# A change to a kernel

A Trainium2 kernel in Tile for eight cores. Each change is traced through the code before it is run; then its result is given, and at the end why.

## The inputs

From the reference program:

~~~python
kernel_name = 'mk_xattn_ffn_d1_seqx_r4_beda4d'
~~~

The reference program's inputs, by name, type and shape, before any split over the cores:

~~~text
x: bfloat16 [4, 512, 512]
ctx_1024: bfloat16 [4, 512, 256]
fside_BxSx2_0: bfloat16 [4, 512, 2]
L0_xattn_Wq: bfloat16 [512, 512]
L0_xattn_Wkv: bfloat16 [256, 1024]
L0_xattn_Wout: bfloat16 [512, 512]
L0_xattn_bout: bfloat16 [512]
L0_ffn_w1: bfloat16 [2048, 512]
L0_ffn_w2: bfloat16 [512, 2048]
L0_ffn_gamma: bfloat16 [512]
~~~

## The kernel

This version passes the check below.

~~~python
import ml_dtypes
import numpy as np
import concourse.bass as bass
import concourse.tile as tile
from concourse import mybir
from concourse.libnrt import PhysicalAddress, get_dma_mask_from_physical
F32 = mybir.dt.float32
F16 = mybir.dt.float16
BF = mybir.dt.bfloat16
ALU = mybir.AluOpType
ACT = mybir.ActivationFunctionType
AX = mybir.AxisListType
ENG = mybir.EngineType
MAGIC = 12582912.0
LIMIT = 240.0 * 240.0
GROUPS = [list(range(8))]
def input_shard_spec():
    b = ("core_a", "core_b")
    e = ("core_a", "core_b", "hbm")
    return {
        "x": (b, "hbm", None),
        "ctx_1024": (b, None, None),
        "fside_BxSx2_0": (b, None, None),
        "L0_ffn_w1": (e, None),
        "L0_ffn_w2": (None, e),
    }
def _consts():
    row = np.arange(128)
    dd = np.arange(16)
    freq = 10000.0 ** (-np.arange(4) / 4.0) / (2 * np.pi)
    fr = freq[(dd % 8) // 2]
    f32c = np.zeros((128, 80), np.float32)
    f32c[:, 56], f32c[:, 57] = 1e-5, 1e-11
    f32c[:, 0:16] = fr[None, :]
    f32c[:, 16:32] = 0.25
    f32c[:, 32:48] = np.where(dd % 2 == 0, 0.5, 0.0)[None, :]
    f32c[:, 48:56] = (row // 16)[:, None] == np.arange(8)[None, :]
    return np.eye(128).astype(ml_dtypes.bfloat16), f32c
def kernel(tc, ins, outs):
    nc = tc.nc
    x, ctx, pos = ins["x"], ins["ctx_1024"], ins["fside_BxSx2_0"]
    Wq, Wkv, Wout = ins["L0_xattn_Wq"], ins["L0_xattn_Wkv"], ins["L0_xattn_Wout"]
    bout, w1, w2, gamma = ins["L0_xattn_bout"], ins["L0_ffn_w1"], ins["L0_ffn_w2"], ins["L0_ffn_gamma"]
    out = outs[0]
    identc, f32c = _consts()
    identd = nc.inline_tensor(identc, name="identc")
    f32d = nc.inline_tensor(f32c, name="f32c")
    V, P, S, T = nc.vector, nc.gpsimd, nc.scalar, nc.tensor
    with (
        tc.tile_pool(name="sb", bufs=1) as sb,
        tc.tile_pool(name="wk", bufs=2) as wk,
        tc.psum_pool(name="psq", bufs=3) as psq,
        tc.psum_pool(name="psu", bufs=1) as psu,
        tc.psum_pool(name="psm", bufs=1) as psm,
        tc.manual_schedule(engines={ENG.Activation, ENG.Pool, ENG.SP}),
    ):
        def sbt(shape, dt, name):
            return sb.tile(shape, dt, name=name)
        once = {}
        def sb1(shape, dt, name):
            if name not in once:
                once[name] = sbt(shape, dt, name)
            return once[name]
        M = psm.tile([128, 512], F32, name="M")
        Ub = psu.tile([128, 512], F32, name="Ub")
        def mh(i, dt, n):
            return M[:, 256 * i : 256 * i + 256].bitcast(dt)[:, 0:n]
        ident = sbt([128, 128], BF, "ident")
        ident16 = sbt([128, 128], F16, "ident16")
        cst = sbt([128, 80], F32, "cst")
        pos6 = sbt([128, 6, 2], BF, "pos6")
        xt = sbt([128, 2, 512], BF, "xt")
        ct = sbt([128, 4, 256], BF, "ct")
        wq = sbt([128, 4, 512], BF, "wq")
        wk_ = sbt([128, 2, 512], BF, "wk_")
        wv = sbt([128, 2, 512], BF, "wv")
        wo = sbt([128, 4, 512], BF, "wo")
        w1s = sbt([128, 2, 512], BF, "w1s")
        w2s = sbt([128, 4, 256], BF, "w2s")
        gam = sbt([128, 512], BF, "gam")
        bo = sbt([1, 512], BF, "bo")
        wkvv = Wkv.rearrange("(c p) f -> p c f", p=128)
        wqv = Wq.rearrange("(c p) f -> p c f", p=128)
        pid = S.partition_id()
        S.dma_start(out=pos6[:, 4:6, :], in_=pos[0, bass.ds((pid % 2) * 256, 256), :].rearrange("(p t) c -> p t c", t=2))
        D = nc.sync.dma_start
        D(out=xt[:], in_=x[0].rearrange("(p t) f -> p t f", t=2))
        D(out=pos6[:, 0:4, :], in_=pos[0].rearrange("(p t) c -> p t c", t=4))
        D(out=cst[:], in_=f32d[:, :])
        D(out=ct[:], in_=ctx[0].rearrange("(p t) f -> p t f", t=4))
        D(out=ident[:], in_=identd[:, :])
        D(out=wk_[:, :, 0:256], in_=wkvv[:, :, 0:256])
        D(out=wq[:, :, 0:256], in_=wqv[:, :, 0:256])
        D(out=wv[:], in_=wkvv[:, :, 512:1024])
        D(out=wk_[:, :, 256:512], in_=wkvv[:, :, 256:512])
        D(out=wq[:, :, 256:512], in_=wqv[:, :, 256:512])
        D(out=w1s[:], in_=w1.rearrange("(c p) f -> p c f", p=128))
        D(out=w2s[:], in_=w2.rearrange("(c p) f -> p c f", p=128))
        D(out=wo[:], in_=Wout.rearrange("(c p) f -> p c f", p=128))
        D(out=bo[:], in_=bout[:].unsqueeze(0))
        D(out=gam[:], in_=gamma[:].partition_broadcast(128))
        one = sbt([128, 1], F32, "one")
        junk = sbt([128, 512], BF, "junk")
        vaug = sbt([128, 4, 32, 18], BF, "vaug")
        onesf = sbt([128, 128], F32, "onesf")
        ones1 = sbt([1, 128], BF, "ones1")
        maskb = sbt([128, 8, 128], BF, "maskb")
        warm = sbt([128, 512], BF, "warm")
        V.memset(warm[:], 0.0)
        V.memset(one[:], 0.0)
        V.memset(vaug[:, :, :, 16], 1.0)
        V.memset(ones1[:], 1.0)
        V.memset(onesf[:], 1.0)
        S.activation(junk[:, 0:1], one[:], ACT.Sin)
        tab = sbt([128, 6, 2, 16], F32, "tab")
        turns = sbt([128, 6, 2, 16], F32, "turns")
        rnd = sbt([128, 192], F32, "rnd")
        fr = cst[:, 0:16].rearrange("p (c j) -> p c j", c=2).unsqueeze(1).to_broadcast([128, 6, 2, 8])
        st = sbt([128, 6], F32, "st")
        mv = sbt([128, 2], F32, "mv")
        var = sbt([128, 2], F32, "var")
        sm1 = sbt([128, 1], F32, "sm1")
        nm1 = sbt([128, 1], F32, "nm1")
        xc = sbt([128, 2, 512], BF, "xc")
        rstd = sbt([128, 2], F32, "rstd")
        V.bn_stats(st[:], xt[:, 0, :])
        V.bn_aggr(mv[:], st[:])
        V.tensor_scalar(xc[:, 0, :], xt[:, 0, :], mv[:, 0:1], None, ALU.subtract)
        V.tensor_copy(var[:, 0:1], mv[:, 1:2])
        for s in range(2):
            V.tensor_tensor(turns[:, :, s, :].rearrange("p t (c j) -> p t c j", c=2),
                            pos6[:].unsqueeze(3).to_broadcast([128, 6, 2, 8]), fr, ALU.mult)
        tf = turns[:].rearrange("p t s d -> p t (s d)")
        V.tensor_tensor(tf, tf, cst[:, 16:48].unsqueeze(1).to_broadcast([128, 6, 32]), ALU.add)
        tf = turns[:].rearrange("p t s d -> p (t s d)")
        V.tensor_scalar(rnd[:], tf, MAGIC, MAGIC, ALU.add, ALU.subtract)
        V.tensor_tensor(rnd[:], tf, rnd[:], ALU.subtract)
        S.activation(junk[:], xt[:, 1, :], ACT.Copy, accum_out=sm1[:])
        S.activation(nm1[:], sm1[:], ACT.Copy, scale=-1.0 / 512)
        S.activation(xc[:, 1, :], xt[:, 1, :], ACT.Identity, bias=nm1[:])
        pw_ = psq.tile([128, 512], F32, name="pwarm", tag="L")
        for _ in range(8):
            T.matmul(pw_[:], lhsT=warm[:, 0:128], rhs=warm[:], start=True, stop=True)
        cT = sbt([128, 2, 512], BF, "cT")
        xT = sbt([128, 4, 256], BF, "xT")
        pc = psq.tile([128, 2, 512], BF, name="ptc", tag="L")
        for c in range(2):
            for t in range(4):
                T.transpose(pc[:, c, 128 * t : 128 * t + 128], ct[:, t, 128 * c : 128 * c + 128], ident[:])
        px = psq.tile([128, 2, 4, 128], BF, name="ptx", tag="L")
        for t in range(2):
            for c in range(4):
                T.transpose(px[:, t, c, :], xc[:, t, 128 * c : 128 * c + 128], ident[:])
        for c in range(2):
            S.copy(cT[:, c, :], pc[:, c, :])
        S.activation(tab[:].rearrange("p t s d -> p (t s d)"), rnd[:], ACT.Sin, scale=2 * np.pi)
        S.preload_act_table_set("natural_log_exp_and_others")
        for t in range(2):
            V.tensor_copy(xT[:, :, 128 * t : 128 * t + 128], px[:, t])
        lnv = sbt([128, 2], F32, "lnv")
        S.activation(junk[:], xc[:, 1, :], ACT.Square, scale=512.0**-0.5, accum_out=var[:, 1:2])
        S.activation(lnv[:], var[:], ACT.Ln, bias=cst[:, 56:57])
        S.activation(rstd[:], lnv[:], ACT.Exp, scale=-0.5)
        V.tensor_copy(maskb[:], cst[:, 48:56].unsqueeze(2).to_broadcast([128, 8, 128]))
        kTa = sbt([128, 4, 512], BF, "kTa")
        qma = sbt([128, 32, 256], BF, "qma")
        kT = [kTa[:, g, :] for g in range(4)]
        qm = [qma[:, 8 * g : 8 * g + 8, :] for g in range(4)]
        hold = {}
        tabk = tab[:, 0:4]
        tabq = sbt([128, 2, 2, 16], F32, "tabq")
        def rope(a, tb, nt, dst, nm, add=V):
            av_ = a.rearrange("p t (h d) -> p t h d", d=16)
            m1 = wk.tile([128, nt, 8, 16], BF, name="m1" + nm)
            m2 = wk.tile([128, nt, 8, 16], BF, name="m2" + nm)
            V.tensor_tensor(m1[:], av_, tb[:, :, 0, :].unsqueeze(2).to_broadcast([128, nt, 8, 16]), ALU.mult)
            for s in range(2):
                V.tensor_tensor(m2[:, :, :, s::2], av_[:, :, :, 1 - s :: 2],
                                tb[:, :, 1, s::2].unsqueeze(2).to_broadcast([128, nt, 8, 8]), ALU.mult)
            add.tensor_tensor(dst, m1[:].rearrange("p t h d -> p (t h d)"), m2[:].rearrange("p t h d -> p (t h d)"), ALU.add)
        def kpe(g, a=None):
            a = M[:].rearrange("p (t f) -> p t f", t=4) if a is None else a
            for t in range(4):
                for c in range(2):
                    T.matmul(a[:, t, :], lhsT=cT[:, c, 128 * t : 128 * t + 128], rhs=wk_[:, c, 128 * g : 128 * g + 128], start=c == 0, stop=c == 1)
            hold["ka", g] = a
            hold["k", g] = wk.tile([128, 512], BF, name="kr")
        def krope(g, lo=0, hi=4, add=V):
            rope(hold["ka", g][:, lo:hi, :], tabk[:, lo:hi], hi - lo, hold["k", g][:, 128 * lo : 128 * hi], f"k{hi - lo}", add)
        def ktr(g, E, lo=0, hi=4):
            pt = mh(0, BF, 512)
            for t in range(lo, hi):
                T.transpose(pt[:, 128 * t : 128 * t + 128], hold["k", g][:, 128 * t : 128 * t + 128], ident[:])
            E(kT[g][:, 128 * lo : 128 * hi], pt[:, 128 * lo : 128 * hi])
        def qpe(g, a=None):
            a = M[:, 256:512].rearrange("p (t f) -> p t f", t=2) if a is None else a
            for t in range(2):
                for c in range(4):
                    T.matmul(a[:, t, :], lhsT=xT[:, c, 128 * t : 128 * t + 128], rhs=wq[:, c, 128 * g : 128 * g + 128], start=c == 0, stop=c == 3)
            hold["qa", g] = a
            hold["q", g] = wk.tile([128, 256], BF, name="qr")
            hold["qT", g] = sbt([128, 256], BF, f"qT{g}")
        def qrope(g, lo=0, hi=2, add=V):
            rope(hold["qa", g][:, lo:hi, :], tabq[:, lo:hi], hi - lo, hold["q", g][:, 128 * lo : 128 * hi], f"q{hi - lo}", add)
        def qtr(g, E, lo=0, hi=2):
            pt = mh(1, BF, 256)
            for t in range(lo, hi):
                T.transpose(pt[:, 128 * t : 128 * t + 128], hold["q", g][:, 128 * t : 128 * t + 128], ident[:])
            E(hold["qT", g][:, 128 * lo : 128 * hi], pt[:, 128 * lo : 128 * hi])
        def mask(g, t, h0=0, h1=8):
            n = h1 - h0
            V.tensor_tensor(qm[g][:, h0:h1, 128 * t : 128 * t + 128],
                            hold["qT", g][:, 128 * t : 128 * t + 128].unsqueeze(1).to_broadcast([128, n, 128]),
                            maskb[:, h0:h1, :], ALU.mult)
        vps = {}
        def vpe(t2):
            a = psq.tile([128, 2, 512], F32, name="va", tag="L")
            for i in range(2):
                t = 2 * t2 + i
                for c in range(2):
                    T.matmul(a[:, i, :], lhsT=cT[:, c, 128 * t : 128 * t + 128], rhs=wv[:, c, :], start=c == 0, stop=c == 1)
                vps[t] = a[:, i, :]
        def vev(t, E):
            E(vaug[:, t, :, 0:16], vps[t].rearrange("p (h d) -> p h d", d=16))
        Lt, Pt, U = {}, {}, {}
        order = [(0, 0), (1, 0), (0, 1), (1, 1), (0, 2), (0, 3), (1, 2), (1, 3)]
        steps = [(t, g, kt) for t, g in order for kt in range(4)]
        def qk(s):
            t, g, kt = steps[s]
            L = psq.tile([128, 2, 512], F32, name="L")
            for i in range(2):
                T.matmul(L[:, i, :], lhsT=kT[g][:, 128 * kt : 128 * kt + 128],
                         rhs=qm[g][:, 4 * i : 4 * i + 4, 128 * t : 128 * t + 128], start=True, stop=True)
            Lt[s] = L
        def ex(s):
            p = wk.tile([128, 8, 128], BF, name="Pt", bufs=3)
            S.activation(p[:].rearrange("p h q -> p (h q)"), Lt[s][:].rearrange("p a b -> p (a b)"), ACT.Exp, scale=0.25)
            Pt[s] = p
        def av(s):
            t, g, kt = steps[s]
            if kt == 0:
                i = s // 4 % 2
                U[t, g] = Ub[:, 136 * i : 136 * i + 136].rearrange("p (h d) -> p h d", d=17)
            for h in range(8):
                T.matmul(U[t, g][:, h, :], lhsT=Pt[s][:, h, :], rhs=vaug[:, kt, 8 * g + h, 0:17],
                         start=(kt == 0 and h == 0), stop=kt == 3, skip_group_check=True)
        an = sbt([128, 2, 512], BF, "an")
        aT = sbt([128, 4, 256], BF, "aT")
        def norm(t, g):
            u = U[t, g]
            rc = wk.tile([128, 8], F32, name="rc")
            V.reciprocal(rc[:], u[:, :, 16])
            V.tensor_tensor(an[:, t, 128 * g : 128 * g + 128].rearrange("p (h d) -> p h d", d=16), u[:, :, 0:16],
                            rc[:].unsqueeze(2).to_broadcast([128, 8, 16]), ALU.mult)
        def atr(t, g0, g1, E):
            if g0 == 3:
                pt = Ub[:, 272:336].bitcast(BF).rearrange("p (g q) -> p g q", g=1)
            else:
                pt = mh(0, BF, 128 * (g1 - g0)).rearrange("p (g q) -> p g q", q=128)
            for g in range(g0, g1):
                T.transpose(pt[:, g - g0, :], an[:, t, 128 * g : 128 * g + 128], ident[:])
            E(aT[:, g0:g1, 128 * t : 128 * t + 128], pt)
        blk = sbt([128, 8], BF, "blk")
        V.tensor_copy(blk[:], cst[:, 48:56])
        sqk = sbt([128, 4, 512], BF, "sqk")
        sqq = sbt([128, 4, 256], BF, "sqq")
        flag = sbt([1, 1], mybir.dt.int32, "flag")
        def sq(g):
            P.tensor_tensor(sqk[:, g, :], kT[g], kT[g], ALU.mult)
            P.tensor_tensor(sqq[:, g, :], hold["qT", g][:], hold["qT", g][:], ALU.mult)
        def bound():
            mx = sbt([128, 2], BF, "mx")
            m2 = sbt([1, 2], F32, "mx2")
            for g in range(4):
                for t in range(6):
                    src = sqk[:, g, 128 * t : 128 * t + 128] if t < 4 else sqq[:, g, 128 * (t - 4) : 128 * (t - 3)]
                    o = 32 * t + 8 * g
                    T.matmul(M[:, o : o + 8], lhsT=src, rhs=blk[:], start=True, stop=True)
            V.tensor_reduce(mx[:, 0:1], M[:, 0:128], AX.X, ALU.max)
            V.tensor_reduce(mx[:, 1:2], M[:, 128:192], AX.X, ALU.max)
            pt = mh(0, BF, 256)
            for j in range(2):
                T.transpose(pt[0:1, 128 * j : 128 * j + 128], mx[:, j : j + 1], ident[:])
            V.tensor_reduce(m2[:], pt[0:1, :].rearrange("p (j q) -> p j q", j=2), AX.X, ALU.max)
            V.tensor_scalar(flag[:], m2[:, 0:1], m2[:, 1:2], LIMIT, ALU.mult, ALU.is_le)
        def with_max():
            with tc.For_i(0, 32, 1) as h:
                for t in range(2):
                    l = psq.tile([128, 512], F32, name="fl", tag="L")
                    T.matmul(l[:], lhsT=qma[:, bass.ds(h, 1), 128 * t : 128 * t + 128].rearrange("p o q -> p (o q)"),
                             rhs=kTa[:, bass.ds(h // 8, 1), :].rearrange("p o k -> p (o k)"), start=True, stop=True)
                    nm = wk.tile([128, 1], F32, name="fnm")
                    sm = wk.tile([128, 1], F32, name="fsm")
                    rs = wk.tile([128, 1], F32, name="frs")
                    V.tensor_reduce(nm[:], l[:], AX.X, ALU.max)
                    V.tensor_scalar(nm[:], nm[:], -0.25, None, ALU.mult)
                    p = wk.tile([128, 512], BF, name="fp")
                    pT = wk.tile([128, 512], BF, name="fpT")
                    S.activation(p[:], l[:], ACT.Exp, bias=nm[:], scale=0.25, accum_out=sm[:])
                    pt = psq.tile([128, 512], BF, name="fpt", tag="L")
                    for k in range(4):
                        T.transpose(pt[:, 128 * k : 128 * k + 128], p[:, 128 * k : 128 * k + 128], ident[:])
                    V.tensor_copy(pT[:], pt[:])
                    u = psq.tile([128, 16], F32, name="fu", tag="L")
                    for k in range(4):
                        T.matmul(u[:], lhsT=pT[:, 128 * k : 128 * k + 128],
                                 rhs=vaug[:, k, bass.ds(h, 1), 0:16].rearrange("p o d -> p (o d)"), start=k == 0, stop=k == 3)
                    V.reciprocal(rs[:], sm[:])
                    V.tensor_scalar(an[:, t, bass.ds(h * 16, 16)], u[:], rs[:], None, ALU.mult)
        W = {}
        def wsum():
            ab = sbt([128, 2], F32, "ab")
            V.tensor_reduce(ab[:, 0:1], w1s[:].rearrange("p a b -> p (a b)"), AX.X, ALU.add, apply_absolute_value=True)
            V.tensor_reduce(ab[:, 1:2], w2s[:].rearrange("p a b -> p (a b)"), AX.X, ALU.add, apply_absolute_value=True)
            aball = sbt([128, 8, 2], F32, "aball")
            with tc.collective(replica_groups=GROUPS, shared_outs=[aball[:]], sems=1) as cc:
                (recv,) = cc.sems
                inc = cc.remote_dma_broadcast_einops(aball[:], ab[:], remote_sem=recv, repeat="R p f -> S p R f")
                cc.wait_inc(recv, inc, acquire=[aball[:]])
            W["aball"] = aball
        mean = sbt([128, 2], F32, "mean")
        mean127 = sbt([128, 2], F32, "mean127")
        sc = sbt([128, 2], F32, "sc")
        lim = sbt([128, 2, 2], F32, "lim")
        part = sbt([128, 2], F32, "part")
        def wpart():
            V.tensor_reduce(part[:], W["aball"][:].rearrange("p r f -> p f r"), AX.X, ALU.add)
        def wscale():
            pt = M[:, 0:2]
            T.matmul(pt, lhsT=onesf[:], rhs=part[:], start=True, stop=True)
            V.tensor_scalar(mean[:], pt, 1.0 / (2048 * 512), 1e-5, ALU.mult, ALU.max)
            V.reciprocal(sc[:], mean[:])
            V.tensor_scalar(mean127[:], mean[:], 1.0 / 127.0, None, ALU.mult)
            for j, f in enumerate((1.25, -1.25)):
                V.tensor_scalar(lim[:, j, :], mean[:], f, None, ALU.mult)
        def wclip(i):
            w = (w1s if i == 0 else w2s)[:].rearrange("p a b -> p (a b)")
            c = wk.tile([128, 1024], BF, name="wc", bufs=1)
            r = wk.tile([128, 1024], F16, name="wr")
            V.tensor_scalar(c[:], w, lim[:, 0, i : i + 1], lim[:, 1, i : i + 1], ALU.min, ALU.max)
            V.tensor_scalar(r[:], c[:], sc[:, i : i + 1], 1536.0, ALU.mult, ALU.add)
            W["r", i] = r
            W["t", i] = sbt([128, 1024], BF, f"wt{i}")
        def wtr(i, h, E):
            pt = mh(h, F16, 512)
            r = W["r", i]
            for j in range(4):
                if i == 0:
                    c, o = 2 * h + j // 2, j % 2
                    src = r[:, 512 * o + 128 * c : 512 * o + 128 * c + 128]
                else:
                    src = r[:, 256 * j + 128 * h : 256 * j + 128 * h + 128]
                T.transpose(pt[:, 128 * j : 128 * j + 128], src, ident16[:])
            V.tensor_scalar(W["t", i][:, 512 * h : 512 * h + 512], pt, 1536.0, None, ALU.subtract)
        def wsend(i):
            ev = sbt([128, 8, 1024], BF, f"wt{i}all")
            with tc.collective(replica_groups=GROUPS, shared_outs=[ev[:]], sems=1) as cc:
                (recv,) = cc.sems
                inc = cc.remote_dma_broadcast_einops(ev[:], W["t", i][:], remote_sem=recv, repeat="R p f -> S p R f")
                cc.wait_inc(recv, inc, acquire=[ev[:]])
            W["all", i] = ev
        y2 = [sbt([128, 512], BF, f"y2{t}") for t in range(2)]
        F = {}
        def wouta(t):
            a = M
            T.matmul(a[:], lhsT=ident[:], rhs=xt[:, t, :], start=True, stop=False)
            T.matmul(a[:], lhsT=ones1[:], rhs=bo[:], start=False, stop=False)
            F["y1p", t] = a
        def woutb(t, g):
            T.matmul(F["y1p", t][:], lhsT=aT[:, g, 128 * t : 128 * t + 128], rhs=wo[:, g, :], start=False, stop=g == 3 or (t, g) == (1, 2), skip_group_check=(t, g) == (1, 3))
        def ln2a(t):
            a = F["y1p", t]
            F["y1", t] = sb1([128, 512], F32, f"y1_{t}")
            s6 = sb1([128, 6], F32, f"s6{t}")
            m2 = sb1([128, 2], F32, f"m2v{t}")
            lv = sb1([128, 1], F32, f"lv{t}")
            sinv = sb1([128, 1], F32, f"sinv{t}")
            V.bn_stats(s6[:], a[:])
            V.bn_aggr(m2[:], s6[:])
            F["ln", t] = m2, lv, sinv
        def ln2b(t):
            a, y1 = F["y1p", t], F["y1", t]
            m2, lv, sinv = F["ln", t]
            S.activation(lv[:], m2[:, 1:2], ACT.Ln, bias=cst[:, 57:58], scale=1.0 + 1e-6)
            S.activation(sinv[:], lv[:], ACT.Exp, scale=-0.5)
            S.copy(y1[:], a[:])
            gz = sb1([128, 512], F32, f"gz{t}")
            V.scalar_tensor_tensor(gz[:], a[:], m2[:, 0:1], gam[:], ALU.subtract, ALU.mult)
            am = sb1([128, 1], F32, f"am{t}")
            V.tensor_reduce(am[:], gz[:], AX.X, ALU.max, apply_absolute_value=True)
            A = sb1([128, 1], F32, f"A{t}")
            rA = sb1([128, 1], F32, f"rA{t}")
            dq = sb1([128, 1], F32, f"dq{t}")
            V.tensor_scalar(A[:], am[:], sinv[:], 1e-5, ALU.mult, ALU.max)
            V.reciprocal(rA[:], A[:])
            V.scalar_tensor_tensor(rA[:], rA[:], 127.0, sinv[:], ALU.mult, ALU.mult)
            zq = sb1([128, 512], F16, f"zq{t}")
            V.tensor_scalar(zq[:], gz[:], rA[:], 1536.0, ALU.mult, ALU.add)
            V.tensor_scalar(dq[:], A[:], mean127[:, 0:1], None, ALU.mult)
            F["zq", t], F["dq", t] = zq, dq
        def ztr(t):
            pt = mh(1, F16, 512).rearrange("p (c q) -> p c q", c=4)
            for c in range(4):
                T.transpose(pt[:, c, :], F["zq", t][:, 128 * c : 128 * c + 128], ident16[:])
            zT = sb1([128, 4, 128], BF, f"zT{t}")
            V.tensor_scalar(zT[:], pt, 1536.0, None, ALU.subtract)
            F["zT", t] = zT
            F["hh", t] = sb1([128, 2048], BF, f"hh{t}")
            F["hm", t] = sb1([128, 4], F32, f"hm{t}")
            F["hq", t] = sb1([128, 2048], F16, f"hq{t}")
            F["hT", t] = sb1([128, 16, 128], BF, f"hT{t}")
        def ffn1(t, b):
            w1v = W["all", 0][:].rearrange("p r (c o) -> p r c o", c=4)
            a = psq.tile([128, 2, 512], F32, name="hp", tag="L")
            for i in range(2):
                for c in range(4):
                    T.matmul(a[:, i, :], lhsT=F["zT", t][:, c, :], rhs=w1v[:, 4 * b + 2 * i : 4 * b + 2 * i + 2, c, :], start=c == 0, stop=c == 3)
            F["hp", t, b] = a
        def gelu(t, b):
            for i in range(2):
                o = 1024 * b + 512 * i
                S.activation(F["hh", t][:, o : o + 512], F["hp", t, b][:, i, :], ACT.Gelu, scale=F["dq", t][:])
        def hmax(t, b):
            for i in range(2):
                o = 1024 * b + 512 * i
                V.tensor_reduce(F["hm", t][:, 2 * b + i : 2 * b + i + 1], F["hh", t][:, o : o + 512], AX.X, ALU.max, apply_absolute_value=True)
        def hquant(t):
            hh, hm, hq = F["hh", t], F["hm", t], F["hq", t]
            A2 = sbt([128, 1], F32, f"A2{t}")
            rA2 = sbt([128, 1], F32, f"rA2{t}")
            dq2 = sbt([128, 1], F32, f"dq2{t}")
            V.tensor_reduce(A2[:], hm[:], AX.X, ALU.max)
            V.tensor_scalar(A2[:], A2[:], 1.0 / 127.0, 1e-5 / 127.0, ALU.mult, ALU.max)
            V.reciprocal(rA2[:], A2[:])
            for b in range(4):
                V.tensor_scalar(hq[:, 512 * b : 512 * b + 512], hh[:, 512 * b : 512 * b + 512], rA2[:], 1536.0, ALU.mult, ALU.add)
            V.tensor_scalar(dq2[:], A2[:], mean[:, 1:2], None, ALU.mult)
            F["dq2", t] = dq2
        def htr(t, b):
            if b == 0:
                F["pth", t] = psq.tile([128, 16, 128], F16, name="pth", tag="L")
            pt = F["pth", t][:, 4 * b : 4 * b + 4, :]
            for c in range(4):
                T.transpose(pt[:, c, :], F["hq", t][:, 128 * (4 * b + c) : 128 * (4 * b + c) + 128], ident16[:])
            dst = F["hT", t][:, 4 * b : 4 * b + 4, :]
            if b % 2 == 0:
                S.activation(dst, pt, ACT.Copy, bias=-1536.0)
            else:
                V.tensor_scalar(dst, pt, 1536.0, None, ALU.subtract)
        def ffn2(t, b, lo=0, hi=512):
            w2v = W["all", 1][:].rearrange("p r (c o) -> p r c o", c=2)
            if b == 0 and lo == 0:
                F["acc", t] = psq.tile([128, 2, 512], F32, name="acc", tag="L")
            for c in range(4 * b, 4 * b + 4):
                T.matmul(F["acc", t][:, lo // 256, 0 : hi - lo], lhsT=F["hT", t][:, c, :], rhs=w2v[:, c // 2, c % 2, lo:hi], start=c == 0, stop=c == 15)
        def yout(t, lo=0, hi=512):
            V.scalar_tensor_tensor(y2[t][:, lo:hi], F["acc", t][:, lo // 256, 0 : hi - lo], F["dq2", t][:], F["y1", t][:, lo:hi], ALU.mult, ALU.add)
        pieces = [(0, 0, 512), (1, 0, 256), (1, 256, 512)]
        gall = [sbt([128, 8, hi - lo], BF, f"gall{i}") for i, (t, lo, hi) in enumerate(pieces)]
        for g_ in gall:
            P.memset(g_[:], 0.0)
        def to_rank0(arm):
            base = arm.logical - arm.logical % 8
            pas = [p for p in map(PhysicalAddress.from_phys, range(arm.pa.phys // 8 * 8, arm.pa.phys // 8 * 8 + 8))]
            rank = {p.to_logical() - base: p for p in pas}
            return arm.logical % 8, rank, lambda r: get_dma_mask_from_physical(rank[r].phys, rank[0].phys)
        ov = out[:].flatten_outer_dims().rearrange("(r p t) f -> p r t f", r=8, t=2)
        def send(cc, i):
            t, lo, hi = pieces[i]
            whole, slot, src = gall[i][:], lambda r: gall[i][:, r, :], y2[t][:, lo:hi]
            for arm in tc.SwitchCoreId([ENG.Pool], n=128):
                me, rank, mask = to_rank0(arm)
                if me == 0:
                    cc.wait_entry_barrier(synchronizes=[whole])
                    cc.wait_inc(cc.sems[i], sum(mask(r).bit_count() for r in range(1, 8)), acquire=[whole])
                else:
                    cc.remote_dma(slot(me), src, remote_sem=cc.sems[i], pid=rank[0].pnc, routing_id=rank[0].rid, dma_engine_mask=mask(me))
        vc = V.tensor_copy
        kq0 = psq.tile([128, 2, 512], F32, name="kq0", tag="L")
        kpe(0, kq0[:, 0].rearrange("p (t f) -> p t f", t=4))
        qpe(0, kq0[:, 1, 0:256].rearrange("p (t f) -> p t f", t=2))
        vpe(0)
        vpe(1)
        krope(0, 0, 2)
        for t in range(2):
            V.tensor_scalar(tabq[:, t], tab[:, 4 + t], rstd[:, t : t + 1], None, ALU.mult)
        qrope(0, 0, 1)
        vev(0, S.copy)
        ktr(0, S.copy, 0, 2)
        qtr(0, S.copy, 0, 1)
        vev(1, S.copy)
        krope(0, 2, 4)
        mask(0, 0, 0, 4)
        mask(0, 0, 4, 8)
        ktr(0, S.copy, 2, 4)
        vev(2, S.copy)
        vev(3, S.copy)
        qrope(0, 1, 2)
        V.tensor_copy(ident16[:], ident[:])
        L = lambda f, *a: (lambda: f(*a))
        beside = {
            0: [L(qtr, 0, vc, 1, 2), L(mask, 0, 1)],
            1: [L(kpe, 1), L(krope, 1)],
            2: [L(qpe, 1), L(qrope, 1)],
            4: [L(ktr, 1, vc), L(qtr, 1, vc), L(mask, 1, 0)],
            5: [L(norm, 0, 0), L(mask, 1, 1), L(sq, 0), L(sq, 1)],
            6: [L(kpe, 2), L(krope, 2, 0, 4, P)],
            7: [L(qpe, 2), L(qrope, 2, 0, 2, P), wsum],
            8: [L(norm, 1, 0)],
            10: [L(ktr, 2, vc)],
            11: [L(qtr, 2, vc), L(mask, 2, 0), L(mask, 2, 1), L(sq, 2)],
            12: [L(kpe, 3), L(krope, 3, 0, 4, P)],
            13: [L(qpe, 3), L(norm, 0, 1), L(qrope, 3, 0, 2, P), wpart],
            15: [L(ktr, 3, vc)],
            16: [L(qtr, 3, vc), L(mask, 3, 0), L(mask, 3, 1), L(sq, 3)],
            17: [wscale, L(norm, 1, 1), L(wclip, 0), L(wclip, 1)],
            19: [L(wtr, 0, 0, 0), L(wtr, 0, 1, 0), L(wsend, 0)],
            20: [L(norm, 0, 2)],
            21: [L(wtr, 1, 0, 0), L(wtr, 1, 1, 0), L(wsend, 1)],
            23: [bound],
            24: [L(norm, 0, 3)],
            25: [L(atr, 0, 0, 4, vc)],
            26: [L(wouta, 0), L(woutb, 0, 0), L(woutb, 0, 1)],
            27: [L(woutb, 0, 2), L(woutb, 0, 3), L(ln2a, 0)],
            28: [L(norm, 1, 2)],
            29: [L(ln2b, 0)],
            31: [L(ztr, 0), L(atr, 1, 0, 3, vc), L(wouta, 1)] + [L(woutb, 1, g) for g in range(3)],
        }
        for s in range(3):
            qk(s)
        for s in range(32):
            ex(s)
            if s + 3 < 32:
                qk(s + 3)
            av(s)
            for f in beside.get(s, ()):
                f()
        norm(1, 3)
        safe = nc.values_load(flag[:], min_val=0, max_val=1)
        with tc.If(safe == 0, preferred_fallthrough_block=False):
            with_max()
            atr(0, 0, 4, vc)
            wouta(0)
            for g in range(4):
                woutb(0, g)
            ln2a(0)
            ln2b(0)
            ztr(0)
            atr(1, 0, 3, vc)
            wouta(1)
            for g in range(3):
                woutb(1, g)
        with tc.collective(replica_groups=GROUPS, shared_outs=[g_[:] for g_ in gall], sems=3) as cc:
            atr(1, 3, 4, vc)
            woutb(1, 3)
            ln2a(1)
            ln2b(1)
            for b in range(2):
                ffn1(0, b)
            S.activation(junk[:, 0:1], one[:], ACT.Gelu)
            gelu(0, 0)
            gelu(0, 1)
            ztr(1)
            hmax(0, 0)
            hmax(0, 1)
            hquant(0)
            for b in range(2):
                ffn1(1, b)
                gelu(1, b)
                hmax(1, b)
            for b in range(4):
                htr(0, b)
            hquant(1)
            for b in range(4):
                ffn2(0, b)
            yout(0)
            send(cc, 0)
            for b in range(4):
                htr(1, b)
            for h in range(2):
                for b in range(4):
                    ffn2(1, b, 256 * h, 256 * h + 256)
                yout(1, 256 * h, 256 * h + 256)
                send(cc, 1 + h)
        D(out=ov[:, 0, 0], in_=y2[0][:])
        D(out=ov[:, 1:8, 0], in_=gall[0][:, 1:8])
        for h in range(2):
            D(out=ov[:, 0, 1, 256 * h : 256 * h + 256], in_=y2[1][:, 256 * h : 256 * h + 256])
            D(out=ov[:, 1:8, 1, 256 * h : 256 * h + 256], in_=gall[1 + h][:, 1:8])
~~~

## The check

Each version is built for the chip and then run in the instruction-level simulator with its race detector on. The run must end, and the outputs must be finite and agree with the reference within bounds. A version can fail by a data race, a semaphore race, a deadlock, NaN or inf, wrong values, a read of memory that it has not written, or a refusal by the build. The simulator fills memory that was never written with NaN and refuses most reads of bytes that still belong to an earlier tile. Tile gives a tile its slot at its first write; tiles of one tag take their slots in the order in which the code first writes them, while other ready work may be reordered; a deadlock over slots is found when the kernel is built.

## Change 1, to the kernel above

~~~diff
--- before.py
+++ after.py
@@ -308,10 +308,20 @@
                     V.reciprocal(rs[:], sm[:])
                     V.tensor_scalar(an[:, t, bass.ds(h * 16, 16)], u[:], rs[:], None, ALU.mult)
         W = {}
+        wab = [sbt([128, 1024], BF, f"wab{i}") for i in range(2)]
+        onesb = sbt([128, 1], BF, "onesb")
+        V.memset(onesb[:], 1.0)
+        def wabs(i):
+            w = (w1s if i == 0 else w2s)[:].rearrange("p a b -> p (a b)")
+            P.tensor_scalar(wab[i][:], w, -1.0, None, ALU.mult)
+            P.tensor_tensor(wab[i][:], wab[i][:], w, ALU.max)
         def wsum():
             ab = sbt([128, 2], F32, "ab")
-            V.tensor_reduce(ab[:, 0:1], w1s[:].rearrange("p a b -> p (a b)"), AX.X, ALU.add, apply_absolute_value=True)
-            V.tensor_reduce(ab[:, 1:2], w2s[:].rearrange("p a b -> p (a b)"), AX.X, ALU.add, apply_absolute_value=True)
+            pt = M[:, 0:2]
+            for i in range(2):
+                for c in range(8):
+                    T.matmul(pt[:, i : i + 1], lhsT=wab[i][:, 128 * c : 128 * c + 128], rhs=onesb[:], start=c == 0, stop=c == 7)
+            V.tensor_copy(ab[:], pt)
             aball = sbt([128, 8, 2], F32, "aball")
             with tc.collective(replica_groups=GROUPS, shared_outs=[aball[:]], sems=1) as cc:
                 (recv,) = cc.sems
@@ -498,22 +508,20 @@
         qrope(0, 1, 2)
         V.tensor_copy(ident16[:], ident[:])
         L = lambda f, *a: (lambda: f(*a))
+        wabs(0)
+        wabs(1)
         beside = {
-            0: [L(qtr, 0, vc, 1, 2), L(mask, 0, 1)],
-            1: [L(kpe, 1), L(krope, 1)],
-            2: [L(qpe, 1), L(qrope, 1)],
-            4: [L(ktr, 1, vc), L(qtr, 1, vc), L(mask, 1, 0)],
-            5: [L(norm, 0, 0), L(mask, 1, 1), L(sq, 0), L(sq, 1)],
-            6: [L(kpe, 2), L(krope, 2, 0, 4, P)],
-            7: [L(qpe, 2), L(qrope, 2, 0, 2, P), wsum],
-            8: [L(norm, 1, 0)],
-            10: [L(ktr, 2, vc)],
-            11: [L(qtr, 2, vc), L(mask, 2, 0), L(mask, 2, 1), L(sq, 2)],
-            12: [L(kpe, 3), L(krope, 3, 0, 4, P)],
-            13: [L(qpe, 3), L(norm, 0, 1), L(qrope, 3, 0, 2, P), wpart],
-            15: [L(ktr, 3, vc)],
-            16: [L(qtr, 3, vc), L(mask, 3, 0), L(mask, 3, 1), L(sq, 3)],
-            17: [wscale, L(norm, 1, 1), L(wclip, 0), L(wclip, 1)],
+            0: [L(qtr, 0, vc, 1, 2), L(mask, 0, 1), L(kpe, 1), L(krope, 1), L(qpe, 1), L(qrope, 1)],
+            1: [L(ktr, 1, vc), L(qtr, 1, vc), L(mask, 1, 0), L(mask, 1, 1)],
+            4: [L(norm, 0, 0), L(kpe, 2), L(krope, 2), L(qpe, 2), L(qrope, 2)],
+            5: [L(ktr, 2, vc), L(qtr, 2, vc), L(mask, 2, 0), L(mask, 2, 1)],
+            8: [L(norm, 1, 0), wsum, L(sq, 0), L(sq, 1)],
+            10: [L(kpe, 3), L(krope, 3), L(qpe, 3), L(qrope, 3)],
+            11: [L(ktr, 3, vc), L(qtr, 3, vc), L(mask, 3, 0), L(mask, 3, 1)],
+            12: [L(norm, 0, 1)],
+            14: [wpart, L(sq, 2), L(sq, 3)],
+            16: [L(norm, 1, 1)],
+            17: [wscale, L(wclip, 0), L(wclip, 1)],
             19: [L(wtr, 0, 0, 0), L(wtr, 0, 1, 0), L(wsend, 0)],
             20: [L(norm, 0, 2)],
             21: [L(wtr, 1, 0, 0), L(wtr, 1, 1, 0), L(wsend, 1)],
~~~

### Trace

1. The hunks in order.
   - Hunk 1 adds `wab` (two [128,1024] BF tiles) and `onesb` ([128,1] BF, memset on Vector). It also adds `wabs(i)`, two Pool instructions per weight.
   - In `wsum`, two Vector reductions give way to 16 matmuls into `M[:, 0:2]` and a Vector copy to `ab`. The collective is untouched.
   - Hunk 2 issues `wabs(0)` and `wabs(1)` before the step loop. It moves the K/Q work of groups 1 to 3, the norms, `sq`, `wsum`, `wpart` and `wscale` to other steps. The rope adds of groups 2 and 3 go from Pool to Vector.

2. Do the new names have writers? `onesb` gets `V.memset(onesb[:], 1.0)` over its whole extent. `wab[i]` is written in full by `P.tensor_scalar(wab[i][:], w, -1.0, None, ALU.mult)`, then by `P.tensor_tensor(..., ALU.max)`. `w` is `w1s` or `w2s`, loaded by whole-tile DMAs. `wabs` runs before the loop and `wsum` at step 8, so every byte has a writer.

3. Are the Pool operands legal? All are in SBUF and BF, and the Trainium skill forbids Pool only PSUM. The second instruction reads what the first wrote; each Q7 core reads only its own 16 partitions, so the cross-core hazard does not arise, and Tile tracks the RAW in any case. Output and first input of the max are the same range at the same step, so the in-place form is elementwise.

4. Is the sum still right? Negation in BF is exact, so max(-w, w) is |w|. For i=0, c runs 0, 3, 7 over columns 0:128, 384:512, 896:1024, and output row m gains the sum over p of |w[p,128c+m]|. Column i of `ab` over 128 rows therefore totals all 131072 entries, as before, only spread differently over partitions. `wpart` sums the ranks and `wscale` multiplies by an all-ones matrix over partitions, so only the total matters. Accumulation is fp32 in PSUM. Dividing by 2048*512 = 8*131072 still matches.

5. Do the two accumulation groups harm each other? Column 0 takes c=0..7 and stops before column 1 begins with `start=c == 0`. That start clears the bank's written bits but not its data. Column 0 is complete by then, so its data stands. The output is [128,1] fp32 and operands are BF with 128 rows: legal.

6. Can another start in bank M fall between c=0 and c=7? Neighbours on M are `qtr(2)` at step 5 (columns 256:512) and `kpe(3)` at step 10. A transpose landing between would clear the bits and make the next matmul overwrite the partial sum. Tile orders pairs of different engines on one bank of one tensor, and keeps two TensorE accesses there in queue order. `qtr(2)` is followed by a Vector evacuation on M, after which `wsum`'s matmuls come. Then `V.tensor_copy(ab[:], pt)` reads the bank before `kpe(3)`. Those Vector accesses fence the group on both sides.

7. Do K and Q arrive before `qk`? At step s, `qk(s+3)` is written before `beside[s]`.
   - Group 1, t=0 begins at step 8, so its first `qk` is at s=5; `ktr`, `qtr` and both masks are at 1.
   - Group 2, t=0 begins at 16, `qk` at s=13; masks at 5.
   - Group 3, t=0 begins at 20, `qk` at s=17; masks at 11.
   All precede.

8. Is M overwritten too soon in the merged entries? Step 0: `qtr(0)` evacuates 256:512, `kpe(1)` writes all 512, `krope(1)` reads them, `qpe(1)` rewrites 256:512, `qrope(1)` reads. Each reuse is a WAR that Tile tracks. Step 1 then runs `ktr` on 0:256 and `qtr` on 256:512. Steps 4/5 and 10/11 repeat this shape.

9. Could slots deadlock? `kr` and `qr` have two. Group 2's `kr` is first written at step 4 and needs group 0's, whose last reader `ktr(0, ..., 2, 4)` is before the loop. Group 3's at 10 needs group 1's, read at step 1. `m1k4` and its kin are consumed inside one `rope`. PSUM tags are unchanged, `wsum` using the standing M.

10. Are the norms in time? U alternates by s//4%2.
    - (0,0) fills half 0 in steps 0-3, is normed at 4, and half 0 restarts at av(8).
    - (1,0) fills in 4-7, is normed at 8, reused at 12.
    - (0,1) is normed at 12, reused at 16; (1,1) at 16, reused at 20.
    The start at av(4) clears bits but leaves half 0's finished data for the norm.

11. Pool order and a hang: Pool is manually scheduled. It now holds the `gall` memsets, `wabs`, then `sq(0)`, `sq(1)` after `wsum`. If the collective's wait sits on Pool, `sq` is delayed, yet no core's `ab` needs `sq`: it needs `wabs`, earlier on Pool, plus matmuls and a Vector copy. No cross-core cycle forms. `sq(2)`, `sq(3)` at 14 follow `qtr(3)` at 11; `bound` at 23 reads all four. `wpart` at 14 follows `wsum`, and `wscale` at 17 still precedes `wclip`.

12. Space: the fixed tiles come to roughly 164 KiB and `wk` to about 28 KiB, near 192 KiB before the change. The additions are 4096 bytes plus a small padded tile, about 196 KiB against some 208 KiB usable. The margin exceeds 5 KiB.

13. No fault was found. The riskiest new access is the 16-matmul group in `M[:, 0:2]`; it is closed by the ordered Vector evacuations around it, ending with `V.tensor_copy(ab[:], pt)`. The forecast is a pass, with residual doubt about the schedule of Pool around the collective.

Verdict before the run: it passes the check (chance of passing: 86 in 100).

### Result

The version was refused by the build.

~~~text
AssertionError: tensor_tensor on nc.gpsimd: max with in0 dt.bfloat16, in1 dt.bfloat16 and out dt.bfloat16 has no Pool-engine datapath: with a floating-point out the Pool engine runs only pow, or add, subtract and mult on floating-point inputs (neuron-cc: NCC_IBIR766 "the Pool engine only supports pow/add/subtract/mult for float TensorTensor", or NCC_IXCG966 / NCC_IXCG083 when in0 is a 32- or 64-bit integer); use nc.vector.tensor_tensor
~~~

## Trying a fix

The build refuses a `tensor_tensor` on `nc.gpsimd` whose operation is `max` and whose two inputs and output are bfloat16. Pool has only pow, add, subtract and mult for that float case. The change set it off with the second line of `wabs`, `P.tensor_tensor(wab[i][:], wab[i][:], w, ALU.max)`: `wab[i]` is BF and `w` views `w1s` or `w2s`, also BF. The first call, `wabs(0)`, already meets it, and the same line serves `wabs(1)`. One repair is to supply max(-w, w) from an engine with that datapath. The message names `nc.vector.tensor_tensor`. Only this line moves: the negation stays on Pool and the sums stay on TensorE. The other Pool `tensor_tensor` calls, in `sq`, are mult on BF and permitted; the Pool rope adds are gone.

~~~diff
--- before.py
+++ after.py
@@ -315,5 +315,5 @@
             w = (w1s if i == 0 else w2s)[:].rearrange("p a b -> p (a b)")
             P.tensor_scalar(wab[i][:], w, -1.0, None, ALU.mult)
-            P.tensor_tensor(wab[i][:], wab[i][:], w, ALU.max)
+            V.tensor_tensor(wab[i][:], wab[i][:], w, ALU.max)
         def wsum():
             ab = sbt([128, 2], F32, "ab")
~~~

Vector takes the same two BF operands in SBUF, both starting at partition 0, and Tile orders it after Pool's negation and before the matmuls of `wsum`. No tile or byte is added. The values stay exact. Vector gains two instructions before the loop; none waits on anything later. The first refusal could have hidden a fault in the regrouped steps or the 16-matmul group in `M`, but the accesses around both appear ordered, so a pass is likely. Chance of passing: 87 in 100.

The patched version passed the check.

The run confirms that the refusal is gone and that the moved steps and the sums in `M` pass together; no run tested those hunks alone, and the patched version was not run on a chip. The patch cures the fault and adds no extra order. It gives up part of the change: two elementwise passes, one per weight, go to Vector instead of Pool. No other printed line needs the same mending.

## Why change 1 failed

The rule that decides the case comes from the build's own check: what Pool can run depends on the form of the instruction and the dtypes of its output and inputs, and the two-tensor form with a floating-point output has a short list of operations: pow, or add, subtract and mult on floating-point inputs. Shapes, memory and the in-place form play no part.

The Pool `tensor_tensor` calls of the kernel before the change stay inside the list: `sq` uses `ALU.mult`, and `rope` with `add=P` uses `ALU.add`.

The trace in hindsight. Step 3 went wrong. It asked whether the Pool operands are legal and answered from memory space and dtype alone: "All are in SBUF and BF, and the Trainium skill forbids Pool only PSUM." That turns one stated prohibition into a complete list; whether Pool has `max` between two float tensors was assumed. The printed code gave a warning: no two-tensor Pool call before the change was anything but a mult or an add, so this `max` was new to that engine and needed a check of its own.

Step 3 also relied on each Q7 core keeping to its own 16 partitions; that is sound here because all operands start at partition 0, but it answered a different question.

Step 1 has a slip that did not decide the case: it lists `wscale` and the norms among the work moved to other steps, but `wscale` stays at step 17 and `norm(1, 0)` at step 8, as do the norms from step 20 on.

Step 11 left open whether the collective's wait sits on Pool. `cc.wait_inc` by default only declares the count and holds no engine, so `sq(0)` and `sq(1)` are not held behind it.

Steps 6 and 8 give `qtr` the columns 256:512 of `M`. It uses 256 BF elements of that half, which are columns 256:384 at most; the bank and the order are the same, so nothing turns on it.

The arithmetic of step 4 carries over to the patched version, which computes the same max on Vector. Steps 5 to 10, on the bank, the schedule and the slots, and the estimate of step 12 that the tiles fit, agree with that version's pass, though the run measured none of them singly.

To carry over. When elementwise work is moved to Pool, check the ALU operation against what that instruction form supports there for the output dtype, as well as memory and dtype: a float `tensor_tensor` takes pow, add, subtract or mult, and `max` is refused.
